# A change to a kernel

A Trainium2 kernel in Tile for eight cores. Each change is traced through the code before it is run; then its result is given, and at the end why.

## The inputs

From the reference program:

~~~python
kernel_name = 'mk_seq_preln_d1_jaxref_r2_728c2d'
_drawn_inputs = setup_float32
def setup_float32(seed: int=0):
    np.random.seed(seed)
    _w = jnp.asarray
    def _L0_attn_setup():
        import jax, jax.numpy as jnp
        import numpy as np
        FP32_EPS = 1.1920929e-07
        def rms_norm(x):
            return x * jax.lax.rsqrt(jnp.mean(x * x, axis=-1, keepdims=True) + FP32_EPS)
        key = jax.random.key(0)
        k1, k2, k3, k4 = jax.random.split(key, 4)
        n_embd, n_qkv = (512, 512)
        B, T = (4, 4096)
        def casted_init(k, out_f, in_f):
            s = 3.0 ** 0.5 * in_f ** (-0.5)
            return jax.random.uniform(k, (out_f, in_f), jnp.float32, -s, s)
        return {'x': jax.random.normal(k1, (B, T, n_embd), jnp.float32), 'w_qkv': casted_init(k2, 3 * n_qkv, n_embd), 'w_swiglu': casted_init(k3, 2 * n_embd, n_qkv), 'w_out': casted_init(k4, n_embd, n_embd)}
    _L0_attn_in = _L0_attn_setup()
    def _L0_ffn_setup():
        import jax, jax.numpy as jnp
        import numpy as np
        E = 8
        K = 2
        B, S, H = (4, 1024, 512)
        key = jax.random.key(0)
        k1, k2, k3 = jax.random.split(key, 3)
        hidden_states = jax.random.normal(k1, (B, S, H), dtype=jnp.float32)
        weight = jax.random.normal(k2, (E, H, H), dtype=jnp.float32) * 0.02
        bias = jnp.zeros((E, H), dtype=jnp.float32)
        router_weight = jax.random.normal(k3, (E, H), dtype=jnp.float32) * 0.01
        router_bias = jnp.zeros((E,), dtype=jnp.float32)
        return {'hidden_states': hidden_states, 'weight': weight, 'bias': bias, 'router_weight': router_weight, 'router_bias': router_bias}
    _L0_ffn_in = _L0_ffn_setup()
    _d = {'L0_attn_x': _L0_attn_in['x'], 'L0_attn_w_qkv': _L0_attn_in['w_qkv'], 'L0_attn_w_swiglu': _L0_attn_in['w_swiglu'], 'L0_attn_w_out': _L0_attn_in['w_out'], 'L0_ffn_weight': _L0_ffn_in['weight'], 'L0_ffn_bias': _L0_ffn_in['bias'], 'L0_ffn_router_weight': _L0_ffn_in['router_weight'], 'L0_ffn_router_bias': _L0_ffn_in['router_bias']}
    _x0 = _d['L0_attn_x']
    _d['L0_attn_x'] = jax.random.normal(jax.random.fold_in(jax.random.key(0), 1), (8, 1024, 512), dtype=_x0.dtype)
    del _x0
    return _d
def setup_float32(seed=0):
    import zlib
    import numpy as np
    out = dict(_drawn_inputs(seed))
    spreads = {'L0_ffn_bias': (0.0, 0.1), 'L0_ffn_router_bias': (0.0, 0.1)}
    factors = {'L0_attn_w_qkv': 2.906}
    for name, (base, spread) in spreads.items():
        noise = np.random.default_rng([zlib.crc32(name.encode()), seed]).standard_normal(out[name].shape)
        drawn = base * np.exp(spread * noise) if base else spread * noise
        out[name] = jnp.asarray(drawn.astype(out[name].dtype))
    for name, factor in factors.items():
        out[name] = (out[name] * factor).astype(out[name].dtype)
    return out
def setup_inputs():
    return {k: jnp.asarray(v).astype(jnp.bfloat16) for k, v in setup_float32(0).items()}
~~~

## The kernel

This version passes the check below. Parts that the changes do not touch are left out, as marked.

~~~python
import numpy as np
import ml_dtypes
from concourse import bass, mybir
from contextlib import ExitStack
from concourse.libnrt import PhysicalAddress
from concourse.replica_groups import get_dma_mask_from_physical, logical_to_physical_core_id
BF = mybir.dt.bfloat16
F32 = mybir.dt.float32
U32 = mybir.dt.uint32
ACT = mybir.ActivationFunctionType
ALU = mybir.AluOpType
ET = mybir.EngineType
D = 512
KC = 4
NT = 8
NE = 8
SPT = (0, 1, 2, 3, 4)
NS = len(SPT)
NJ = 2 * NS + 7
NTR = 2
CAP = NS * 128
LN_EPS = 1e-5
RMS_EPS = 1.1920929e-07
COL = 0.000527
NB = 43
BASE = dict(xn=2, xnT=2, w=2, eq=2, kv=2, y=2, yT=2, sg=1, zT=2, hi=3, lo=1, hiT=3, loT=1, hm=3, ot=2, X=5, XT=2, Y=3, Y1=2, junk=1)
MAXB = {'X': 7, 'XT': 3, 'Y': 3, 'hm': 9, 'ot': 9, 'Y1': 6}
LAT = 0.2
TB = (16.0, 15.0, 28.0, 54.0, 75.0, 81.0, 91.0, 93.0)
NW = 4
TW = 75.0
PC = 340.0
PBA = 85.0
PBB = 90.0
PSL = 10
SLACK = 0.06
ALPHA = 1.5
PR0 = 15.0
PF = 310.0
PB = 50.0
FOFF = (73, 60, 60, 60, 60, 28, 28, 70)
def input_shard_spec():
    return {"L0_attn_x": (("core_a", "core_b", "hbm"), None, None)}
class Plan:
    def __init__(self, caps):
        self.caps = caps
        self.ops = []
        self.last_w = {}
        self.readers = {}
        self.tag = {}
        self.users = {}
        self.fix = {}
    def op(self, eng, dur, fn, r=(), w=(), alloc=(), prio=0.0, after=0.0):
        i = len(self.ops)
        deps = set()
        for key, tag in alloc:
            self.tag[key] = tag
        for k in r:
            deps.update(self.last_w.get(k, ()))
        for k in w:
            deps.update(self.last_w.get(k, ()))
            deps.update(self.readers.get(k, ()))
        for k in w:
            self.last_w[k] = [i]
            self.readers[k] = []
        for k in r:
            self.readers.setdefault(k, []).append(i)
        for k in set(r) | set(w):
            self.users[k] = self.users.get(k, 0) + 1
        deps.discard(i)
        self.ops.append(dict(eng=eng, dur=dur, fn=fn, deps=deps, keys=set(r) | set(w), alloc=[k for k, _ in alloc], prio=prio, after=after))
        return i
    def order(self):
        ops = self.ops
# ... lines 75 to 78 left out
        for i, o in enumerate(ops):
            for d in o["deps"]:
                succ[d].append(i)
        free = {t: [(0.0, j) for j in range(c)] for t, c in self.caps.items()}
        used = {t: 0 for t in BASE}
# ... lines 84 to 86 left out
        for i in range(n - 1, -1, -1):
            bl[i] = ops[i]["dur"] + max([bl[j] + (LAT if ops[j]["eng"] != ops[i]["eng"] else 0.0) for j in succ[i]], default=0.0)
        lastuse = {}
        eng = {}
        ready = [i for i in range(n) if left[i] == 0]
        seq = []
        while ready:
            best = None
            for i in ready:
                o = ops[i]
                s = max(eng.get(o["eng"], 0.0), o["after"])
                for d in o["deps"]:
                    s = max(s, fin[d] + (LAT if ops[d]["eng"] != o["eng"] else 0.0))
                need = {}
                ok = True
# ... lines 102 to 118 left out
                if not ok:
                    continue
                c = (max(s, eng.get(o["eng"], 0.0) + SLACK), ALPHA * o["prio"] - bl[i], i, s)
                if best is None or c < best:
                    best = c
            assert best is not None, ("stuck", [(ops[i]["eng"], ops[i]["alloc"], sorted(ops[i]["keys"], key=str)[:4], ops[i]["prio"]) for i in ready][:20], {k: len(v) for k, v in free.items()})
            _, _, i, s = best
            o = ops[i]
            ready.remove(i)
            e = s + o["dur"]
            fin[i] = e
            eng[o["eng"]] = e
            for k in o["alloc"]:
                t = self.tag[k]
# ... lines 133 to 141 left out
            for k in o["keys"]:
                lastuse[k] = max(lastuse.get(k, 0.0), e)
                users[k] -= 1
                if users[k] == 0 and k in self.tag:
                    t = self.tag[k]
                    if t in BASE:
                        used[t] -= 1
                        t = "B"
                    free[t].append((lastuse[k], self.slot[k]))
            seq.append((s, i))
            for j in succ[i]:
                left[j] -= 1
                if left[j] == 0:
                    ready.append(j)
        assert len(seq) == n
        return [i for _, i in sorted(seq, key=lambda z: z[0])]
def kernel(tc, ins, outs):
    nc = tc.nc
    x_d = ins["L0_attn_x"]
    wqkv_d = ins["L0_attn_w_qkv"]
    wsw_d = ins["L0_attn_w_swiglu"]
    wo_d = ins["L0_attn_w_out"]
    we_d = ins["L0_ffn_weight"]
    be_d = ins["L0_ffn_bias"]
    rw_d = ins["L0_ffn_router_weight"]
    rb_d = ins["L0_ffn_router_bias"]
    out = outs[0]
    p = np.arange(128)
# ... lines 170 to 178 left out
    iota_np[:, 8:8 + 8 * NS] = np.tile(np.arange(NS) * 128.0, 8)
    iota_np[:, 56:] = np.repeat(np.arange(NJ), 8)
    e1 = np.float32(1e-6)
    rows = []
    for _ in range(3):
        b = np.float32(np.asarray(e1).astype(ml_dtypes.bfloat16))
        rows.append(b)
        e1 = np.float32(e1 - b)
    eps_np = np.tile(np.array(rows, np.float32)[:, None], (1, 512)).astype(ml_dtypes.bfloat16)
# ... lines 188 to 191 left out
    CAPS = dict(B=NB, tr=2 * NTR, mm=6 - NTR, X=5, XT=2, Y=3, Y1=2, mk=2, xn=2, xnT=2, junk=1, w=2, eq=2, kv=2, den=1, y=2, yT=2, eg=1, sg=1, zT=2, h=1, hi=3, lo=1,
                hiT=3, loT=1, mb=1, hm=3, ot=2)
    with ExitStack() as st:
# ... lines 195 to 198 left out
        cst = cp.tile([128, 512], BF, name="cst")
        sel = cp.tile([8, 8, 128], BF, name="sel")
        iota_t = cp.tile([128, 56 + NJ * 8], F32, name="iota")
# ... lines 202 to 205 left out
        x_sb = cp.tile([128, NT, D], BF, name="x_sb")
        xall = cp.tile([128, NT, D], F32, name="xall")
        epsr = cp.tile([3, D], BF, name="epsr")
        bc = cp.tile([128, 3], F32, name="bc")
        cst32 = cp.tile([128, 8], F32, name="cst32")
        mhalf = cp.tile([128, 8], F32, name="mhalf")
        every = [cp.tile([128, 8, D], BF, name=f"ev{t}") for t in range(NT)]
        we = cp.tile([128, NE, KC, D], BF, name="we")
        be = cp.tile([8, D], BF, name="be")
        bk = [cp.tile([128, D], BF, name=f"bk{i}") for i in range(NB)]
        rw_n = bk[5]
        rb = cp.tile([1, 8], BF, name="rb")
        wqT = [cp.tile([128, 8, KC, 64], BF, name=f"wqT{j}") for j in range(3)]
        wswT = cp.tile([128, 8, KC, 128], BF, name="wswT")
        woT = cp.tile([128, 8, KC, 64], BF, name="woT")
        dp = st.enter_context(tc.tile_pool(name="dr", bufs=1, space=bass.MemoryType.DRAM))
        Xs = dp.tile([8 * CAP + 7 * 128, D], BF, name="Xs")
        Ys = dp.tile([NJ * 128, D], BF, name="Ys")
        keep = {}
        for t in SPT:
            keep["m0", t] = cp.tile([128, 8], F32, name=f"m0_{t}")
            keep["m1", t] = cp.tile([128, 8], F32, name=f"m1_{t}")
            keep["r", t] = cp.tile([128, 2], F32, name=f"r_{t}")
        nreg = cp.tile([1, 2 * NJ], mybir.dt.int32, name="nreg")
        mine = {}
        rwT = cp.tile([128, KC, 8], BF, name="rwT")
        cw = pp.tile([128, D], F32, name="cw")
        ckv = pp.tile([128, D], F32, name="ckv")
        mmb = [pp.tile([128, D], F32, name=f"mm{i}") for i in range(CAPS["mm"])]
        trb = [pp.tile([128, D], F32, name=f"tr{i}") for i in range(NTR)]
# ... lines 236 to 243 left out
        wq_s = wqkv_d[:, :].rearrange("(j q) d -> q j d", j=3)[bass.ds(pid * 64, 64)]
        wq_n = bk[0:3]
        wsw_n = bk[3]
        wo_n = bk[4]
        for j in (0, 2):
            nc.sync.dma_start(out=wq_n[j][0:64, :], in_=wq_s[:, j])
        nc.scalar.preload_act_table_set("natural_log_exp_and_others")
        nc.sync.dma_start(out=x_sb[:, 1:2], in_=xr[:, 1:2])
# ... lines 252 to 266 left out
        P = Plan(CAPS)
        T = {}
        C = {}
        def wt(key, shape, dt):
            tag = key[0]
            if tag in BASE:
                a = bk[P.slot[key]][:]
                T[key] = a if len(shape) == 2 else a.rearrange("p (a b) -> p a b", a=shape[1])
                return T[key]
            T[key] = wp.tile(shape, dt, name=tag, tag=tag, bufs=CAPS[tag])
            return T[key]
        def ps(key, shape, dt):
            s = P.slot[key]
            if P.tag[key] == "mm":
                a = mmb[s][:]
            else:
                a = trb[s // 2][:, (s % 2) * 256:(s % 2 + 1) * 256]
            n = 1
            for d in shape[1:]:
                n *= d
            if dt is BF:
                a = a.bitcast(BF)
            a = a[0:shape[0], 0:n]
            if len(shape) == 3:
                a = a.rearrange("p (a b) -> p a b", a=shape[1])
            T[key] = a
            return T[key]
        V, S, G, PE = nc.vector, nc.scalar, nc.gpsimd, nc.tensor
        def small(key, shape, dt=F32, bufs=4):
            T[key] = sp.tile(shape, dt, name=key[0], tag=key[0], bufs=bufs)
            return T[key]
        def cost(e, n, x=1.0):
            return {"A": 0.055 + n * 0.000833, "D": 0.07 + n * 0.00104 * x, "G": 0.12 + n * 0.0017 * x, "P": n * COL}[e]
        def transposes(key, src, rows=128):
            t = ps(key, [128, KC, rows], BF)
            idn = ident if rows == 128 else ident[0:rows, 0:rows]
            for k in range(KC):
                PE.transpose(t[:, k, :], src(k), idn)
        def wtrans(nm, src, rows, scale, eng, dst, sem, after, prio):
            key = ("trw", nm)
            idn = ident if rows == 128 else ident[0:rows, 0:rows]
            def tr():
                t = ps(key, [128, KC, rows], BF)
                for k in range(KC):
                    PE.transpose(t[:, k, :], src(k), idn)
            mtag = "Y" if nm[0] == "q" else "XT"
            P.fix["stg", nm] = {("q", 0): 0, ("q", 1): 1, ("q", 2): 2, "sw": 3, "o": 4}[nm]
            P.op("L", 0.0, lambda: None, w=[("stg", nm)], alloc=[(("stg", nm), "X")], prio=-9)
            P.op("P", 0.5, tr, r=[("stg", nm)], w=[key], alloc=[(key, "tr")], after=after, prio=prio)
            def evac():
                mine[nm] = bk[P.slot["mine", nm]][:, 0:KC * rows].rearrange("p (c f) -> p c f", c=KC)
                if eng == "D":
                    V.tensor_scalar(mine[nm], T[key][:], scale, None, ALU.mult)
                else:
                    S.mul(mine[nm], T[key][:], scale)
            P.op(eng, 0.4, evac, r=[key, ("stg", nm)], w=[("mine", nm)], alloc=[(("mine", nm), mtag)], prio=prio)
            def send():
                cc = cc_box[0]
                cc.remote_dma_broadcast_einops(dst[:], mine[nm], remote_sem=cc.sems[sem], repeat="R p c f -> S p R c f")
                cc.wait_inc(cc.sems[sem], 16, acquire=[dst[:]])
            P.op("G", 0.4, send, r=[("mine", nm)], w=[("wsent", nm)], prio=prio)
            P.op("X" + str(nm), 3.5, lambda: None, r=[("wsent", nm)], w=[("w", nm)], prio=prio)
        def rsq_ops(o, i, tmp, eps, r, w, prio, n):
            P.op("D", 0.1, lambda: V.tensor_scalar(tmp(), i(), eps, None, ALU.add), r=r, w=[(w, "t")], prio=prio)
            P.op("G", 0.5 + 0.1 * (n - 1), lambda: G.tensor_tensor(o(), tmp(), mhalf[:, 0:n], ALU.pow), r=[(w, "t")], w=[w], prio=prio)
        def stats(t0, t1, after, prio):
            n = t1 - t0
            mv = cp.tile([128, n, 2], F32, name=f"mv{t0}")
            s = cp.tile([128, 7, n], F32, name=f"st{t0}")
            for t in range(t0, t1):
                def f(t=t):
                    bs = sp.tile([128, 6], F32, name="bs", tag="bs")
                    V.bn_stats(bs[:], x_sb[:, t, :])
                    V.bn_aggr(mv[:, t - t0, :], bs[:])
                P.op("D", 0.8, f, w=[("mv", t)], after=after, prio=prio)
            m, v = mv[:, :, 0], mv[:, :, 1]
            rstd, sc, nms, rp1, nmr = (s[:, i, :] for i in range(5))
            tmp = s[:, 5:7, :]
            def f1():
                V.tensor_scalar(s[:, 6, :], v, 1.0 + RMS_EPS, RMS_EPS * LN_EPS, ALU.mult, ALU.add)
                V.tensor_scalar(s[:, 5, :], v, LN_EPS, None, ALU.add)
            P.op("D", 0.15, f1, r=[("mv", t) for t in range(t0, t1)], w=[("q", t0)], prio=prio)
            P.op("G", 0.5 + 0.2 * n - 0.1, lambda: G.tensor_tensor(s[:, 0:2, :], tmp, mhalf[:, 0:2 * n].rearrange("p (a n) -> p a n", a=2), ALU.pow), r=[("q", t0)], w=[("rst", t0)], prio=prio)
            P.op("D", 0.09, lambda: V.scalar_tensor_tensor(nms, m, -1.0, sc, ALU.mult, ALU.mult), r=[("rst", t0)], w=[("stat", t) for t in range(t0, t1)], prio=prio)
            def f3():
                V.scalar_tensor_tensor(nmr, m, -1.0, rstd, ALU.mult, ALU.mult)
                V.tensor_scalar(rp1, rstd, 1.0, None, ALU.add)
            P.op("D", 0.17, f3, r=[("rst", t0)], w=[("stat2", t) for t in range(t0, t1)], prio=prio + 3)
            for t in range(t0, t1):
                C[t] = [z[:, t - t0:t - t0 + 1] for z in (sc, nms, rp1, nmr)]
        cc_box = []
        shared = [w[:] for w in wqT] + [wswT[:], woT[:]] + [e[:] for e in every]
        cc_box.append(st.enter_context(tc.collective(replica_groups=[list(range(8))], shared_outs=shared, sems=6 + NT)))
        P.fix["rwn",] = 5
        P.op("L", 0.0, lambda: None, w=[("rwn",)], alloc=[(("rwn",), "Y1")], prio=-10)
        P.fix["zero",] = 6
        P.op("L", 0.0, lambda: None, w=[("zero",)], alloc=[(("zero",), "ot")], prio=-10)
        P.fix["stg", "k0"], P.fix["stg", "k1"], P.fix["stg", "k2"], P.fix["stg", "k3"] = 1, 7, 8, 9
        for i, b in enumerate((0, 1, 2, 3)):
            nm = "k%d" % b
            key = ("trw", nm)
            P.op("L", 0.0, lambda: None, w=[("stg", nm)], alloc=[(("stg", nm), "X" if b == 0 else "hm")], prio=-9)
            def trk(b=b, key=key):
                transposes(key, lambda c: wk_n[b][:, c * 128:(c + 1) * 128])
            P.op("P", 0.43, trk, r=[("stg", nm)], w=[key], alloc=[(key, "tr")], after=2.9 + 0.2 * i, prio=-5 + .1 * i)
            def evk(b=b, key=key, i=i):
                o = wqT[1][:, 2 * b:2 * b + 2].rearrange("p r c f -> p c r f")
                a = T[key].rearrange("p c (r f) -> p c r f", r=2)
                (V.tensor_copy if i in (0, 2) else S.copy)(o, a)
            e = "D" if i in (0, 2) else "A"
            P.op(e, 0.35 if e == "D" else 0.48, evk, r=[key, ("stg", nm)], w=[("wk", b)], prio=-4 + .1 * i, after=0 if e == "D" else 3.6)
        for i, j in enumerate((0, 2)):
            wtrans(("q", j), lambda k, j=j: wq_n[j][0:64, k * 128:(k + 1) * 128], 64, -1.0 if j == 0 else 1.0, "DA"[i], wqT[j], j, 3.9 + .6 * i, -12 + 3 * i)
        stats(0, 1, 2.4, -8)
        wtrans("sw", lambda k: wsw_n[:, k * 128:(k + 1) * 128], 128, 1.0, "D", wswT, 3, 5.6, 2)
        wtrans("o", lambda k: wo_n[0:64, k * 128:(k + 1) * 128], 64, 1.0, "A", woT, 4, 5.9, 2.5)
        for i in range(2):
            def warm():
                for _ in range(3 if i < 2 else 2):
                    PE.matmul(cw[:, 0:256], lhsT=ident, rhs=cst[:, 0:256], start=True, stop=True, skip_group_check=True)
            P.op("P", 0.65 if i < 2 else 0.35, warm, w=["warm"], after=5.9 + 0.4 * i, prio=50)
        stats(1, 2, 5.0, 5)
        stats(2, 4, 9.5, 10)
        for j in range(6):
            def ld(j=j):
                if j == 0:
                    G.dma_start(out=x_sb[:, 4:8], in_=xr[:, 4:8])
                elif j == 1:
                    nz = 8 * CAP // 128 + 7
                    G.dma_start(out=Xs[:, :].rearrange("(n p) d -> p n d", p=128), in_=bk[6][:].unsqueeze(1).broadcast_to([128, nz, D]))
                else:
                    G.dma_start(out=we[:, 2 * j - 4:2 * j - 2], in_=we_d[2 * j - 4:2 * j - 2].rearrange("e (k p) n -> p e k n", p=128))
            P.op("G", (0.95, 2.1, 0.95, 0.95, 0.95, 0.95)[j], ld, r=[("wsent", "o"), ("wsent", "sw"), ("zero",)] + [("ldq", i) for i in range(j)], w=[("ld", j), ("ldq", j)], prio=(12, 16, 25, 26, 27, 28)[j])
            if j == 1:
                P.op("zf", 24.0, lambda: None, r=[("ld", 1), ("zero",)], w=[("zf",)], prio=3)
        stats(4, 8, 19, 40)
        P.op("P", 0.15, lambda: transposes(("trw", "rw"), lambda k: rw_n[0:8, k * 128:(k + 1) * 128], 8), r=[("rwn",)], w=[("trw", "rw")], alloc=[(("trw", "rw"), "tr")], after=15, prio=18)
        P.op("D", 0.15, lambda: V.tensor_copy(rwT[:], T["trw", "rw"][:]), r=[("trw", "rw")], w=[("rw",)], prio=18)
        msum = [cp.tile([128, 8], BF, name=f"msum{i}") for i in range(2)]
        def sparse_ops(t, k, pr):
            n = SPT.index(t)
            def rank():
                rk = ps(k("rk"), [128, 8], F32)
                PE.matmul(rk[:], lhsT=tri, rhs=T[k("mk")][:], start=True, stop=(n == 0))
                if n > 0:
                    PE.matmul(rk[:], lhsT=ones, rhs=msum[(n - 1) % 2][:], start=False, stop=True)
            P.op("P", 0.15, rank, r=[k("mk"), ("msum", n - 1)], w=[k("rk")], alloc=[(k("rk"), "tr")], prio=pr(16.2))
            def msum_up():
                if n == 0:
                    V.tensor_copy(msum[0][:], T[k("mk")][:])
                else:
                    V.tensor_tensor(msum[n % 2][:], msum[(n - 1) % 2][:], T[k("mk")][:], ALU.add)
            P.op("D", 0.1, msum_up, r=[k("mk"), ("msum", n - 1)], w=[("msum", n)], prio=pr(16.2))
            def slots():
                r = keep["r", t]
                si = small(k("si"), [128, 2], U32)
                for i, m in enumerate(("m0", "m1")):
                    jk = small(("jk", t, i), [128, 8])
                    V.scalar_tensor_tensor(jk[:], T[k("rk")][:], -1.0, keep[m, t][:], ALU.add, ALU.mult, accum_out=r[:, i:i + 1])
                V.scalar_tensor_tensor(si[:], T[k("ixf")][:], float(CAP), r[:], ALU.mult, ALU.add)
            P.op("D", 0.36, slots, r=[k("rk")], w=[k("si")], prio=pr(PSL))
            for i in range(2):
                def scat(i=i):
                    ins_ = G.indirect_dma_start(out=Xs[:, :], out_offset=bass.IndirectOffsetOnAxis(ap=T[k("si")][:, i:i + 1], axis=0),
                                                in_=T[k("hi")][:], in_offset=None)
                    for o in scats:
                        tc.declare_no_dep(ins_.ins if hasattr(ins_, "ins") else ins_, o, reason="the rows of two scatters are disjoint")
                    scats.append(ins_.ins if hasattr(ins_, "ins") else ins_)
                P.op("G", 1.0, scat, r=[k("si"), k("hi")], w=[("scati", t, i)], prio=pr(PSL + .2))
                P.op("s%d_%d" % (t, i), 2.4, lambda: None, r=[("scati", t, i)], w=[("scat", t, i)], prio=pr(PSL + .2))
        scats = []
        def dispatch_ops():
            pr0 = PR0
            if True:
                def counts():
                    t = ps(("cnt",), [128, 8], F32)
                    PE.matmul(t[:], lhsT=ones, rhs=msum[(NS - 1) % 2][:], start=True, stop=True)
                P.op("P", 0.1, counts, r=[("msum", NS - 1)], w=[("cnt",)], alloc=[(("cnt",), "tr")], prio=0)
            T["nt"] = cp.tile([128, 8], F32, name="nt")
            T["sx"] = cp.tile([128, 8], F32, name="sx")
            T["si_"] = cp.tile([128, 8], F32, name="si_")
            big = cp.tile([128, 8 * NS], F32, name="big")
            cmp_ = cp.tile([1, NJ, 8], F32, name="cmp_")
            cm2 = cp.tile([1, NJ, 8], F32, name="cm2")
            ej = cp.tile([1, 4, NJ], F32, name="ej")
# ... lines 452 to 469 left out
            for i in range(NW):
                def warm(i=i):
                    t = ps(("wm", i), [128, D], F32)
                    for _ in range(2):
                        PE.matmul(t[:, 0:256], lhsT=ident, rhs=cst[:, 0:256], start=True, stop=True, skip_group_check=True)
                P.op("P", 0.27, warm, w=[("wm", i)], alloc=[(("wm", i), "mm")], after=TW + 0.7 * i, prio=200)
            for t in SPT:
                def gidx(t=t):
                    gi = small(("gi", t), [128, 2], U32, bufs=NS)
                    g = small(("gf", t), [128, 2])
                    for i, m in enumerate(("m0", "m1")):
                        jk = small(("jk", t, i + 2), [128, 8])
                        V.scalar_tensor_tensor(jk[:], T["sx"][:], 128.0, keep[m, t][:], ALU.mult, ALU.mult, accum_out=g[:, i:i + 1])
                    V.tensor_tensor(gi[:], g[:], keep["r", t][:], ALU.add)
                P.op("D", 0.36, gidx, r=["sx", ("si", t)], w=[("gi", t)], prio=120, after=PBA)
            allsc = [("scat", t, i) for t in SPT for i in range(2)]
            T["rows"] = {}
            def rows(a, b):
                def vl():
                    _, vs = nc.values_load_multi_w_load_instructions(nreg[0:1, a:b], engines=[ET.SP], min_val=0, max_val=8 * CAP + 6 * 128)
                    T["rows"].update(zip(range(a, b), vs))
                P.op("SP", 0.35 + 0.19 * (b - a), vl, r=[("nreg", 0)] + ([("Xi", a - 2)] if a else []), w=[("rows", i) for i in range(a, b)], prio=pr0 + a - 10)
            for j in range(NJ):
                X, XT, Y = ("X", j), ("XT", j), ("Y", j)
                if j in (0, 5, 8, 11, 14):
                    rows(j, {0: 5, 5: 8, 8: 11, 11: 14, 14: NJ}[j])
                def ldx(j=j):
                    wt(("X", j), [128, D], BF)
                    row = T["rows"][j]
                    nc.sync.dma_start(out=T["X", j][:], in_=Xs[bass.ds(row, 128), :])
                P.op("SP", 0.45, ldx, r=[("rows", j)] + allsc, w=[("Xi", j)], alloc=[(X, "X")], prio=pr0 + j)
                P.op("x%d" % j, 2.0, lambda: None, r=[("Xi", j)], w=[X], prio=pr0 + j)
                def trx(j=j):
                    transposes(("trX", j), lambda c: T["X", j][:, c * 128:(c + 1) * 128])
                P.op("P", cost("P", 512), trx, r=[X], w=[("trX", j)], alloc=[(("trX", j), "tr")], prio=pr0 + j)
                e1, e2 = ("A", "D") if j % 2 else ("D", "A")
                def ev1(j=j, e1=e1):
                    o = wt(("XT", j), [128, KC, 128], BF)
                    (V.tensor_copy if e1 == "D" else S.copy)(o[:], T["trX", j][:])
                P.op(e1, cost(e1, 512) * (1 if e1 == "A" else .6), ev1, r=[("trX", j)], w=[XT], alloc=[(XT, "XT")], prio=pr0 + j)
                def mmj(j=j):
                    er = PE.value_load(nreg[0:1, NJ + j:NJ + j + 1], min_val=0, max_val=7)
                    po = ps(("pj", j), [128, D], F32)
                    for c in range(KC):
                        PE.matmul(po[:], lhsT=T["XT", j][:, c, :], rhs=we[:, bass.ds(er, 1), c, :].rearrange("p o n -> p (o n)"), start=(c == 0), stop=(c == KC - 1))
                P.op("P", cost("P", 2048) - 0.02, mmj, r=[XT, ("nreg", 1)], w=[("pj", j)], alloc=[(("pj", j), "mm")], prio=pr0 + j)
                def ev2(j=j, e2=e2):
                    o = wt(("Y", j), [128, D], BF)
                    (V.tensor_copy if e2 == "D" else S.copy)(o[:], T["pj", j][:])
                P.op(e2, cost(e2, 512), ev2, r=[("pj", j)], w=[Y], alloc=[(Y, "Y")], prio=pr0 + j)
                q_, qe, qd = (nc.gpsimd, "G", 0.92) if j < 12 else (nc.sync, "SP", 0.42)
                P.op(qe, qd, lambda j=j, q_=q_: q_.dma_start(out=Ys[j * 128:(j + 1) * 128, :], in_=T["Y", j][:]), r=[Y], w=[("Ys", j)], prio=pr0 + j)
                P.op("Z%d" % j, 2.0, lambda: None, r=[("Ys", j)], w=[("Yd", j)], prio=pr0 + j)
            for t in SPT:
                def k(nm, *a, t=t):
                    return (nm, t) + a
                pf = PF + 3 * t
                x2 = xall[:, t, :]
                def bias(k=k):
                    po = ps(k("pbi"), [128, D], F32)
                    PE.matmul(po[:], lhsT=T[k("mT")][:], rhs=be[:], start=True, stop=True)
                P.op("P", cost("P", 512), bias, r=[k("mT")], w=[k("pbi")], alloc=[(k("pbi"), "mm")], prio=PB, after=PBB)
                P.op("D", cost("D", 512), lambda k=k, x2=x2: V.tensor_tensor(x2, T[k("pbi")][:], x2, ALU.add), r=[k("pbi")], w=[k("x2")], prio=PB)
                for i in range(2):
                    def gat(t=t, i=i, k=k):
                        if i == 0:
                            d = x_sb[:, t, :]
                        else:
                            d = wt(k("Y1"), [128, D], BF)[:]
                        G.indirect_dma_start(out=d, out_offset=None, in_=Ys[:, :], in_offset=bass.IndirectOffsetOnAxis(ap=T["gi", t][:, i:i + 1], axis=0))
                    P.op("G", 1.0, gat, r=[("gi", t)] + [("Yd", j) for j in range(NJ)], w=[k("gt", i)], alloc=[(k("Y1"), "Y1")] if i else (), prio=pf)
                    P.op("W%d_%d" % (i, t), 2.2, lambda: None, r=[k("gt", i)], w=[k("gd", i)], prio=pf)
                P.op("D", cost("D", 512), lambda t=t, x2=x2: V.tensor_tensor(x2, x2, x_sb[:, t, :], ALU.add), r=[k("gd", 0)], w=[k("x2")], prio=pf)
                def fin(k=k, x2=x2):
                    V.tensor_tensor(wt(k("ot"), [128, D], BF)[:], x2, T[k("Y1")][:], ALU.add)
                P.op("D", cost("D", 512), fin, r=[k("gd", 1), k("x2"), k("Y1")], w=[k("ot")], alloc=[(k("ot"), "ot")], prio=pf)
                send_ops(t, pf)
        def send_ops(t, prio, h=None):
# ... lines 548 to 550 left out
            def send():
                cc = cc_box[0]
                sem = cc.sems[si]
                for arm in tc.SwitchCoreId([ET.Pool], n=128):
                    root = arm.logical - arm.logical % 8
                    phys = [logical_to_physical_core_id(root + r, arm.node_id_4) for r in range(8)]
                    masks = [get_dma_mask_from_physical(phys[r], phys[0]) for r in range(8)]
                    r = arm.logical % 8
                    if r == 0:
                        cc.wait_inc(sem, sum(m.bit_count() for m in masks[1:]), acquire=[every[t][:, :, c0:c1]])
                    else:
                        dst = PhysicalAddress.from_phys(phys[0], node_id=arm.node_id_4)
                        cc.remote_dma(every[t][:, r, c0:c1], T[ok][:], remote_sem=sem, pid=dst.pnc, routing_id=dst.rid, dma_engine_mask=masks[r])
            def store():
                for arm in tc.SwitchCoreId([ET.SP], n=128):
                    if arm.logical % 8 == 0:
                        nc.sync.dma_start(out=out_r[t][:, 1:8, c0:c1], in_=every[t][:, 1:8, c0:c1])
            def own():
                for arm in tc.SwitchCoreId([ET.SP], n=128):
                    if arm.logical % 8 == 0:
                        nc.sync.dma_start(out=out_r[t][:, 0, c0:c1], in_=T[ok][:])
            f = (c1 - c0) / D
            P.op("SP", 0.4, own, r=[ok], w=[("owni", t, h)], prio=prio)
            P.op("o%d%s" % (t, h), 2.0, lambda: None, r=[("owni", t, h), ok], w=[("own", t, h)], prio=prio)
            P.op("Q", 0.36 * f, lambda: None, r=[("owni", t, h)], w=[("own2", t, h)], prio=prio)
            P.op("G", 0.55, send, r=[ok], w=[("sent", t, h)], prio=prio)
            P.op("a%d%s" % (t, h), 2.7, lambda: None, r=[("sent", t, h)], w=[("arr", t, h)], prio=prio)
            P.op("SP", 0.4, store, r=[("arr", t, h)], w=[("sto", t, h)], prio=prio)
            P.op("Q", 2.6 * f, lambda: None, r=[("sto", t, h)], w=[("sto2", t, h)], prio=prio)
        def tile_ops(t):
            b0 = TB[t]
            last = t == NT - 1
            def k(nm, *a):
                return (nm, t) + a
            def pr(o):
                return b0 + o
            P.op("G", 0.75, lambda: G.tensor_scalar(xall[:, t, :], x_sb[:, t, :], C[t][2], C[t][3], ALU.mult, ALU.add),
                 r=[("stat2", t)], w=[k("x2")], prio=pr(5))
            e, E_, du = ("D", V, 0.33) if t <= 1 else ("G", G, 0.75)
            P.op(e, du, lambda: E_.tensor_scalar(wt(k("xn"), [128, D], BF)[:], x_sb[:, t, :], C[t][0], C[t][1], ALU.mult, ALU.add),
                 r=[("stat", t)], w=[k("xn")], alloc=[(k("xn"), "xn")], prio=pr(-3) if t else -10)
            P.op("P", cost("P", 512), lambda: transposes(k("trx"), lambda c: T[k("xn")][:, c * 128:(c + 1) * 128]),
                 r=[k("xn")], w=[k("trx")], alloc=[(k("trx"), "tr")], prio=pr(-2) if t else -10)
            P.op("D", 0.35, lambda: V.tensor_copy(wt(k("xnT"), [128, KC, 128], BF)[:], T[k("trx")][:]),
                 r=[k("trx")], w=[k("xnT")], alloc=[(k("xnT"), "xnT")], prio=pr(-1.5) if t else -10)
            def proj(j):
                pq = ps(k("mm", j), [128, D], F32)
                for c in range(KC):
                    PE.matmul(pq[:].rearrange("p (r f) -> p r f", r=8), lhsT=T[k("xnT")][:, c, :], rhs=wqT[j][:, :, c, :], start=(c == 0), stop=(c == KC - 1))
            def square(j, col):
                junk = wt(k("junk", j), [128, D], BF)
                if j == 1:
                    small(k("ms"), [128, 2])
                S.activation(junk[:], T[k("mm", j)][:], ACT.Square, scale=float(D) ** -0.5, accum_out=T[k("ms")][:, col:col + 1])
            def rr():
                r_ = small(k("rr"), [128, 2])
                S.activation(r_[:], T[k("ms")][:], ACT.Ln, bias=bc[:, 0:1])
                S.activation(r_[:], r_[:], ACT.Exp, scale=-0.5)
            for i, j in enumerate((1, 0)):
                P.op("P", cost("P", 2048), lambda j=j: proj(j), r=[k("xnT")] + ([("w", ("q", j))] if j != 1 else [("wk", b) for b in range(4)]), w=[k("mm", j)],
                     alloc=[(k("mm", j), "mm")], prio=pr(i) if t + i else -10)
                P.op("A", cost("A", 512) + 0.1, lambda j=j: square(j, j), r=[k("mm", j)], w=[k("ms", j), k("junk", j)], alloc=[(k("junk", j), "junk")], prio=pr(1 + i))
            P.op("A", 0.44, rr, r=[k("ms", 0), k("ms", 1)], w=[k("rr")], prio=pr(3))
            P.op("P", cost("P", 2048), lambda: proj(2), r=[k("xnT")] + [("w", ("q", 2))], w=[k("mm", 2)],
                 alloc=[(k("mm", 2), "mm")], prio=pr(2))
            P.op("A", 0.57, lambda: S.activation(wt(k("w"), [128, D], BF)[:], T[k("mm", 1)][:], ACT.Exp, scale=T[k("rr")][:, 1:2]),
                 r=[k("rr"), k("mm", 1)], w=[k("w")], alloc=[(k("w"), "w")], prio=pr(3.5))
            P.op("A", 0.57, lambda: S.activation(wt(k("eq"), [128, D], BF)[:], T[k("mm", 0)][:], ACT.Exp, scale=T[k("rr")][:, 0:1]),
                 r=[k("rr"), k("mm", 0)], w=[k("eq")], alloc=[(k("eq"), "eq")], prio=pr(4))
            P.op("D", cost("D", 512), lambda: V.tensor_tensor(wt(k("kv"), [128, D], BF)[:], T[k("w")][:], T[k("mm", 2)][:], ALU.mult),
                 r=[k("w"), k("mm", 2)], w=[k("kv")], alloc=[(k("kv"), "kv")], prio=pr(4))
            def csum(bank, m, src, first):
                if t == 0 and first:
                    if bank is cw:
                        PE.matmul(cw[:], lhsT=ones[0:3, :], rhs=epsr[:], start=True, stop=True, skip_group_check=True)
                    PE.matmul(bank[:], lhsT=m, rhs=src[:], start=(bank is ckv), stop=True, skip_group_check=True)
                else:
                    PE.matmul(bank[:], lhsT=m, rhs=src[:], start=False, stop=True, skip_group_check=True)
            P.op("P", cost("P", 512), lambda: csum(cw, tri, T[k("w")], True), r=[k("w")], w=["cw"], prio=pr(4.5))
            P.op("P", cost("P", 512), lambda: csum(ckv, tri, T[k("kv")], True), r=[k("kv")], w=["ckv"], prio=pr(5))
            P.op("D", cost("D", 512), lambda: V.scalar_tensor_tensor(wt(k("den"), [128, D], F32)[:], T[k("eq")][:], 1.0, cw[:], ALU.add, ALU.mult),
                 r=[k("eq"), "cw"], w=[k("den")], alloc=[(k("den"), "den")], prio=pr(5.5))
            P.op("A", 0.58, lambda: S.activation(T[k("den")][:], T[k("den")][:], ACT.Ln, scale=2.0 ** -20), w=[k("den")], prio=pr(6))
            P.op("A", 0.58, lambda: S.activation(T[k("den")][:], T[k("den")][:], ACT.Exp, scale=-1.0, bias=bc[:, 1:2]), w=[k("den")], prio=pr(6.5))
            P.op("D", cost("D", 512), lambda: V.tensor_tensor(wt(k("y"), [128, D], BF)[:], ckv[:], T[k("den")][:], ALU.mult),
                 r=["ckv", k("den")], w=[k("y")], alloc=[(k("y"), "y")], prio=pr(7))
            if not last:
                P.op("P", cost("P", 512), lambda: csum(cw, ctri, T[k("w")], False), r=[k("w")], w=["cw"], prio=pr(9))
                P.op("P", cost("P", 512), lambda: csum(ckv, ctri, T[k("kv")], False), r=[k("kv")], w=["ckv"], prio=pr(9))
            P.op("P", cost("P", 512), lambda: transposes(k("try"), lambda c: T[k("y")][:, c * 128:(c + 1) * 128]),
                 r=[k("y")], w=[k("try")], alloc=[(k("try"), "tr")], prio=pr(7.5))
            P.op("D", 0.35, lambda: V.tensor_copy(wt(k("yT"), [128, KC, 128], BF)[:], T[k("try")][:]),
                 r=[k("try")], w=[k("yT")], alloc=[(k("yT"), "yT")], prio=pr(8))
            def gu(nm, base):
                pg = ps(k(nm), [128, KC, 128], F32)
                for f in range(4):
                    for c in range(KC):
                        PE.matmul(pg[:, f, :], lhsT=wswT[:, base + f, c, :], rhs=T[k("yT")][:, c, :], start=(c == 0), stop=(c == KC - 1))
            P.op("P", cost("P", 2048), lambda: gu("g", 4), r=[k("yT")] + [("w", "sw")], w=[k("g")], alloc=[(k("g"), "mm")], prio=pr(8.5))
            P.op("P", cost("P", 2048), lambda: gu("u", 0), r=[k("yT")] + [("w", "sw")], w=[k("u")], alloc=[(k("u"), "mm")], prio=pr(9.5))
            P.op("A", cost("A", 512), lambda: S.activation(wt(k("eg"), [128, KC, 128], F32)[:], T[k("g")][:], ACT.Exp, scale=-1.0),
                 r=[k("g")], w=[k("eg")], alloc=[(k("eg"), "eg")], prio=pr(9.6))
            P.op("D", 0.34, lambda: V.tensor_scalar(T[k("eg")][:], T[k("eg")][:], 1e18, None, ALU.min), w=[k("eg")], prio=pr(10))
# ... lines 654 to 656 left out
            P.op("D", cost("D", 512), lambda: V.tensor_tensor(T[k("sg")][:], T[k("sg")][:], T[k("g")][:], ALU.mult), r=[k("g")], w=[k("sg")], prio=pr(11.5))
            P.op("D", cost("D", 512), lambda: V.tensor_tensor(wt(k("zT"), [128, KC, 128], BF)[:], T[k("sg")][:], T[k("u")][:], ALU.mult),
                 r=[k("u"), k("sg")], w=[k("zT")], alloc=[(k("zT"), "zT")], prio=pr(12))
            def attn():
                pa = ps(k("at"), [128, D], F32)
                for c in range(KC):
                    PE.matmul(pa[:].rearrange("p (r f) -> p r f", r=8), lhsT=T[k("zT")][:, c, :], rhs=woT[:, :, c, :], start=(c == 0), stop=(c == KC - 1))
            P.op("P", cost("P", 2048), attn, r=[k("zT")] + [("w", "o")], w=[k("at")], alloc=[(k("at"), "mm")], prio=pr(12.5))
            x2 = xall[:, t, :]
            def res2():
                V.scalar_tensor_tensor(x2, T[k("at")][:], 1.0, x2, ALU.mult, ALU.add, accum_out=small(k("sm"), [128, 1])[:])
            P.op("D", cost("D", 512), res2, r=[k("at")], w=[k("x2"), k("sm")], prio=pr(13))
            P.op("D", 0.08, lambda: V.tensor_scalar(small(k("nm"), [128, 1])[:], T[k("sm")][:], -1.0 / D, None, ALU.mult), r=[k("sm")], w=[k("nm")], prio=pr(13.2))
            def sqx():
                junk = wt(k("junk", 5), [128, D], BF)
                S.activation(junk[:], x2, ACT.Square, bias=T[k("nm")][:], accum_out=small(k("ss"), [128, 1])[:])
            P.op("A", 0.66, sqx, r=[k("x2"), k("nm")], w=[k("ss"), k("junk", 5)], alloc=[(k("junk", 5), "junk")], prio=pr(13.5))
            def rs_add():
                V.tensor_scalar(small(k("rt"), [128, 1])[:], T[k("ss")][:], 1.0 / D, LN_EPS, ALU.mult, ALU.add)
            def rs_pow():
                G.tensor_tensor(small(k("rs"), [128, 1])[:], T[k("rt")][:], mhalf[:, 0:1], ALU.pow)
            P.op("D", 0.08, rs_add, r=[k("ss")], w=[k("rt")], prio=pr(13.6))
            P.op("G", 0.51, rs_pow, r=[k("rt")], w=[k("rs")], prio=pr(13.8))
            P.op("D", 0.46, lambda: V.tensor_scalar(wt(k("h"), [128, D], F32)[:], x2, T[k("nm")][:], T[k("rs")][:], ALU.add, ALU.mult),
                 r=[k("x2"), k("rs"), k("nm")], w=[k("h")], alloc=[(k("h"), "h")], prio=pr(14))
# ... lines 682 to 684 left out
            for i, (nm, src) in enumerate((("hiT", "hi"), ("loT", "lo"))):
                P.op("P", cost("P", 512), lambda nm=nm, src=src: transposes(k("tr" + nm), lambda c: T[k(src)][:, c * 128:(c + 1) * 128]),
                     r=[k(src)], w=[k("tr" + nm)], alloc=[(k("tr" + nm), "tr")], prio=pr(14.6 + .4 * i))
                P.op("A", cost("A", 512), lambda nm=nm: S.copy(wt(k(nm), [128, KC, 128], BF)[:], T[k("tr" + nm)][:]),
                     r=[k("tr" + nm)], w=[k(nm)], alloc=[(k(nm), nm)], prio=pr(14.8 + .4 * i))
            def logits():
                pl = ps(k("pl"), [128, 8], F32)
                for nm, s0 in (("hiT", True), ("loT", False)):
                    for c in range(KC):
                        PE.matmul(pl[:], lhsT=T[k(nm)][:, c, :], rhs=rwT[:, c, :], start=(s0 and c == 0), stop=False)
                PE.matmul(pl[:], lhsT=ones[0:1, :], rhs=rb[:], start=False, stop=True)
            P.op("P", 0.35, logits, r=[k("hiT"), k("loT"), ("rw",)], w=[k("pl")], alloc=[(k("pl"), "tr")], prio=pr(15.5))
            def top():
                lg = T[k("pl")]
# ... lines 699 to 706 left out
                mk = wp.tile([128, 8], BF, name="mk", tag="mk", bufs=2)
# ... lines 708 to 715 left out
            def maskT():
                pm = ps(k("pm"), [8, 128], BF)
                PE.transpose(pm[:], T[k("mk")][:], ident)
            P.op("P", 0.1, maskT, r=[k("mk")], w=[k("pm")], alloc=[(k("pm"), "tr")], prio=pr(16.2))
            P.op("D", 0.15, lambda: V.tensor_copy(small(k("mT"), [8, 128], BF, bufs=NS + 1)[:], T[k("pm")][:]), r=[k("pm")], w=[k("mT")], prio=pr(16.4))
            def pbc(hf):
                pb = ps(k("pb", hf), [128, 4, 128], F32)
                for e in range(4):
                    PE.matmul(pb[:, e, :], lhsT=sel[:, hf * 4 + e, :], rhs=T[k("mT")][:], start=True, stop=True)
            def mbc(hf):
                if hf == 0:
                    wt(k("mb"), [128, 8, 128], BF)
                S.copy(T[k("mb")][:, hf * 4:hf * 4 + 4, :], T[k("pb", hf)][:])
            if t in SPT:
                sparse_ops(t, k, pr)
                return
            for hf in range(2):
                P.op("P", cost("P", 512), lambda hf=hf: pbc(hf), r=[k("mT")], w=[k("pb", hf)], alloc=[(k("pb", hf), "mm")], prio=pr(16.6 + hf * .2))
                P.op("A", cost("A", 512), lambda hf=hf: mbc(hf), r=[k("pb", hf)], w=[k("mb")], alloc=[(k("mb"), "mb")] if hf == 0 else (), prio=pr(16.8 + hf * .2))
            F = FOFF[t]
            halves = ((0, 0, 256), (1, 256, 512)) if last else ((None, 0, D),)
            for h, c0, c1 in halves:
                po_k, ot_k = (k("po"), k("ot")) if h is None else (k("po", h), k("ot", h))
                def moe(e, po_k=po_k, c0=c0, c1=c1):
                    if e == 0:
                        po = ps(po_k, [128, c1 - c0], F32)
                        PE.matmul(po[:], lhsT=T[k("mT")][:], rhs=be[:, c0:c1], start=True, stop=False)
                    po = T[po_k]
                    for c in range(KC):
                        PE.matmul(po[:], lhsT=T[k("hm", e)][:, c, :], rhs=we[:, e, c, c0:c1], start=False, stop=(e == NE - 1 and c == KC - 1))
                for e in range(NE):
                    if not h:
                        P.op("D", 0.35, lambda e=e: V.tensor_tensor(wt(k("hm", e), [128, KC, 128], BF)[:], T[k("hiT")][:], T[k("mb")][:, e:e + 1, :].broadcast_to([128, KC, 128]), ALU.mult),
                             r=[k("hiT"), k("mb")], w=[k("hm", e)], alloc=[(k("hm", e), "hm")], prio=pr(F + e * 2 - 2))
                    P.op("P", (cost("P", 2048) + (cost("P", 512) if e == 0 else 0)) * (c1 - c0) / D, lambda e=e, moe=moe: moe(e), r=[k("hm", e), k("mT")], w=[po_k],
                         alloc=[(po_k, "mm")] if e == 0 else (), prio=pr(F + e * 2 + (h or 0) * 16), after=30.0)
                def fin(po_k=po_k, ot_k=ot_k, c0=c0, c1=c1):
                    V.tensor_tensor(wt(ot_k, [128, D], BF)[:, 0:c1 - c0], T[po_k][:], x2[:, c0:c1], ALU.add)
                    T[ot_k] = T[ot_k][:, 0:c1 - c0]
# ... lines 755 to 761 left out
        st.enter_context(tc.manual_schedule(engines={ET.PE, ET.Activation, ET.DVE, ET.Pool, ET.SP}))
# ... lines 763 to 765 left out
~~~

## The check

Each version is built for the chip and then run in the instruction-level simulator with its race detector on. The run must end, and the outputs must be finite and agree with the reference within bounds. A version can fail by a data race, a semaphore race, a deadlock, NaN or inf, wrong values, a read of memory that it has not written, or a refusal by the build. The simulator fills memory that was never written with NaN and refuses most reads of bytes that still belong to an earlier tile. Tile gives a tile its slot at its first write; tiles of one tag take their slots in the order in which the code first writes them, while other ready work may be reordered; a deadlock over slots is found when the kernel is built.

## Change 1, to the kernel above

~~~diff
--- before.py
+++ after.py
@@ -312,14 +312,14 @@
             mtag = "Y" if nm[0] == "q" else "XT"
             P.fix["stg", nm] = {("q", 0): 0, ("q", 1): 1, ("q", 2): 2, "sw": 3, "o": 4}[nm]
             P.op("L", 0.0, lambda: None, w=[("stg", nm)], alloc=[(("stg", nm), "X")], prio=-9)
-            P.op("P", 0.5, tr, r=[("stg", nm)], w=[key], alloc=[(key, "tr")], after=after, prio=prio)
+            P.op("P", 0.25 if rows == 64 else 0.43, tr, r=[("stg", nm)], w=[key], alloc=[(key, "tr")], after=after, prio=prio)
             def evac():
                 mine[nm] = bk[P.slot["mine", nm]][:, 0:KC * rows].rearrange("p (c f) -> p c f", c=KC)
                 if eng == "D":
                     V.tensor_scalar(mine[nm], T[key][:], scale, None, ALU.mult)
                 else:
                     S.mul(mine[nm], T[key][:], scale)
-            P.op(eng, 0.4, evac, r=[key, ("stg", nm)], w=[("mine", nm)], alloc=[(("mine", nm), mtag)], prio=prio)
+            P.op(eng, 0.27 if rows == 64 else 0.34, evac, r=[key, ("stg", nm)], w=[("mine", nm)], alloc=[(("mine", nm), mtag)], prio=prio)
             def send():
                 cc = cc_box[0]
                 cc.remote_dma_broadcast_einops(dst[:], mine[nm], remote_sem=cc.sems[sem], repeat="R p c f -> S p R c f")
@@ -362,21 +362,26 @@
         P.fix["zero",] = 6
         P.op("L", 0.0, lambda: None, w=[("zero",)], alloc=[(("zero",), "ot")], prio=-10)
         P.fix["stg", "k0"], P.fix["stg", "k1"], P.fix["stg", "k2"], P.fix["stg", "k3"] = 1, 7, 8, 9
+        evs = []
         for i, b in enumerate((0, 1, 2, 3)):
             nm = "k%d" % b
             key = ("trw", nm)
             P.op("L", 0.0, lambda: None, w=[("stg", nm)], alloc=[(("stg", nm), "X" if b == 0 else "hm")], prio=-9)
             def trk(b=b, key=key):
                 transposes(key, lambda c: wk_n[b][:, c * 128:(c + 1) * 128])
-            P.op("P", 0.43, trk, r=[("stg", nm)], w=[key], alloc=[(key, "tr")], after=2.9 + 0.2 * i, prio=-5 + .1 * i)
+            P.op("P", 0.43, trk, r=[("stg", nm)], w=[key], alloc=[(key, "tr")], after=(3.3, 3.7, 4.6, 5.0)[i], prio=-300 + i)
             def evk(b=b, key=key, i=i):
                 o = wqT[1][:, 2 * b:2 * b + 2].rearrange("p r c f -> p c r f")
                 a = T[key].rearrange("p c (r f) -> p c r f", r=2)
-                (V.tensor_copy if i in (0, 2) else S.copy)(o, a)
+                ins_ = (V.tensor_copy if i in (0, 2) else S.copy)(o, a)
+                ins_ = ins_.ins if hasattr(ins_, "ins") else ins_
+                for q_ in evs:
+                    tc.declare_no_dep(ins_, q_, reason="the columns of two row blocks are disjoint")
+                evs.append(ins_)
             e = "D" if i in (0, 2) else "A"
-            P.op(e, 0.35 if e == "D" else 0.48, evk, r=[key, ("stg", nm)], w=[("wk", b)], prio=-4 + .1 * i, after=0 if e == "D" else 3.6)
+            P.op(e, 0.35 if e == "D" else 0.48, evk, r=[key, ("stg", nm)], w=[("wk", b)], prio=-250 + i, after=0 if e == "D" else 3.6)
         for i, j in enumerate((0, 2)):
-            wtrans(("q", j), lambda k, j=j: wq_n[j][0:64, k * 128:(k + 1) * 128], 64, -1.0 if j == 0 else 1.0, "DA"[i], wqT[j], j, 3.9 + .6 * i, -12 + 3 * i)
+            wtrans(("q", j), lambda k, j=j: wq_n[j][0:64, k * 128:(k + 1) * 128], 64, -1.0 if j == 0 else 1.0, "DA"[i], wqT[j], j, 4.1 + .7 * i, -400 + 3 * i)
         stats(0, 1, 2.4, -8)
         wtrans("sw", lambda k: wsw_n[:, k * 128:(k + 1) * 128], 128, 1.0, "D", wswT, 3, 5.6, 2)
         wtrans("o", lambda k: wo_n[0:64, k * 128:(k + 1) * 128], 64, 1.0, "A", woT, 4, 5.9, 2.5)
@@ -588,11 +593,11 @@
                  r=[("stat2", t)], w=[k("x2")], prio=pr(5))
             e, E_, du = ("D", V, 0.33) if t <= 1 else ("G", G, 0.75)
             P.op(e, du, lambda: E_.tensor_scalar(wt(k("xn"), [128, D], BF)[:], x_sb[:, t, :], C[t][0], C[t][1], ALU.mult, ALU.add),
-                 r=[("stat", t)], w=[k("xn")], alloc=[(k("xn"), "xn")], prio=pr(-3) if t else -10)
+                 r=[("stat", t)], w=[k("xn")], alloc=[(k("xn"), "xn")], prio=pr(-3) if t else -350)
             P.op("P", cost("P", 512), lambda: transposes(k("trx"), lambda c: T[k("xn")][:, c * 128:(c + 1) * 128]),
-                 r=[k("xn")], w=[k("trx")], alloc=[(k("trx"), "tr")], prio=pr(-2) if t else -10)
+                 r=[k("xn")], w=[k("trx")], alloc=[(k("trx"), "tr")], prio=pr(-2) if t else -350)
             P.op("D", 0.35, lambda: V.tensor_copy(wt(k("xnT"), [128, KC, 128], BF)[:], T[k("trx")][:]),
-                 r=[k("trx")], w=[k("xnT")], alloc=[(k("xnT"), "xnT")], prio=pr(-1.5) if t else -10)
+                 r=[k("trx")], w=[k("xnT")], alloc=[(k("xnT"), "xnT")], prio=pr(-1.5) if t else -350)
             def proj(j):
                 pq = ps(k("mm", j), [128, D], F32)
                 for c in range(KC):
@@ -608,7 +613,7 @@
                 S.activation(r_[:], r_[:], ACT.Exp, scale=-0.5)
             for i, j in enumerate((1, 0)):
                 P.op("P", cost("P", 2048), lambda j=j: proj(j), r=[k("xnT")] + ([("w", ("q", j))] if j != 1 else [("wk", b) for b in range(4)]), w=[k("mm", j)],
-                     alloc=[(k("mm", j), "mm")], prio=pr(i) if t + i else -10)
+                     alloc=[(k("mm", j), "mm")], prio=pr(i) if t + i else -350)
                 P.op("A", cost("A", 512) + 0.1, lambda j=j: square(j, j), r=[k("mm", j)], w=[k("ms", j), k("junk", j)], alloc=[(k("junk", j), "junk")], prio=pr(1 + i))
             P.op("A", 0.44, rr, r=[k("ms", 0), k("ms", 1)], w=[k("rr")], prio=pr(3))
             P.op("P", cost("P", 2048), lambda: proj(2), r=[k("xnT")] + [("w", ("q", 2))], w=[k("mm", 2)],
~~~

### Trace

1. The diff, in order.
- `wtrans`: the modelled time of `tr` becomes 0.25 or 0.43, and of `evac` 0.27 or 0.34. Same tags ("tr", "Y"/"XT"), same bodies.
- A new Python list `evs`.
- `trk`: `after` becomes (3.3, 3.7, 4.6, 5.0), priority -300+i. It writes "tr" slots in PSUM.
- `evk`: keeps the instruction and calls `tc.declare_no_dep` against every earlier `evk`; priority -250+i. It reads "tr" PSUM and writes `wqT[1]`.
- `wtrans(("q", j))`: `after` 4.1 and 4.8, priorities -400 and -397.
- Tile 0: `xn`, `trx`, `xnT` and the first `proj` take priority -350.

2. Can the new durations and priorities lose a dependency? `Plan.op` builds `deps` from `r` and `w`, and the diff changes neither. `dur`, `prio` and `after` choose the start `s` and the order `seq`, and do not enter `deps`. An op enters `ready` only when `left[j] == 0`, so a producer is always placed before its consumer. Semaphores on real tiles come from the instructions, not from these estimates. This closes on the ready-list rule.

3. Can the new order make `order` stick? The early "tr" users are k0 to k3, q0, q2, tile 0's `trx`, then sw and o, with four slots. Each transpose is followed by an evacuation that needs no other "tr" slot. The evacuations of k0..k3 allocate nothing; those of q0 and q2 take "Y", which has 3. `xnT` takes its own tag with 2. No cycle shows in the printed lines. Part of `order` is left out (102 to 118, 133 to 141), so the slot-picking rule itself is unseen.

4. Do the sends stay sound? `evac` for q0 reads `T[key]` and writes `mine[nm]` in a `bk` buffer; `send` reads it with `r=[("mine", nm)]` and waits 16 on `cc.sems[sem]` with `acquire=[dst[:]]`. Semaphore indices 0, 2, 3, 4 remain distinct per name. Nothing in these lines changed except time.

5. Are the declared columns disjoint? `wqT[1]` is [128, 8, 4, 64] bf16. `wqT[1][:, 2 * b:2 * b + 2]` spans 2·256 = 512 elements: b=0 gives 0..511, b=1 gives 512..1023, b=2 gives 1024..1535, b=3 gives 1536..2047. The stated reason holds for the SBUF writes. `proj(1)` reads all of it; no edge from an `evk` to that matmul is declared away, because `evs` holds only `evk` instructions.

6. Does the handle exist? `ins_ = ins_.ins if hasattr(ins_, "ins") else ins_` is the form `scat` uses. At trip i=0 `evs` is empty; at i=1 one pair is declared, at i=2 two, at i=3 three: six pairs in all. Pairs (0,2) and (1,3) each stay on one engine.

7. Is the output the only memory that two `evk`s touch? No: `a = T[key].rearrange(...)` reads PSUM. `ps` gives `trb[s // 2][:, (s % 2) * 256:(s % 2 + 1) * 256]`. Each `trb[i]` is [128, 512] fp32, 2048 bytes, one bank. Slots 0 and 1 are the halves of one bank, slots 2 and 3 of the other. All 128 partitions are read, so every quadrant is shared. The engines alternate: `V.tensor_copy if i in (0, 2) else S.copy`. The Trainium skill's PSUM page says that two different engines on one bank and quadrant collide, ScalarE read against VectorE read included, even at disjoint columns. Tile orders such a same-bank pair by an edge between the two instructions, and that is the pair named in `declare_no_dep`. The reason string covers the SBUF columns only.

8. Does some other edge order `evk` 0 against `evk` 1? Start times by the model: `trk` 0 runs 3.3 to 3.73. `trk` 1 (after 3.7) starts at 3.73 and ends at 4.16. `evk` 0 on D can start at 3.73 + 0.2 = 3.93, and `evk` 1 on A at 4.16 + 0.2 = 4.36. `seq` sorts by start: `trk` 0, `trk` 1, `evk` 0, `evk` 1. If k0 and k1 share a bank, `trk` 1 (PE write) precedes `evk` 0 in the order, so `evk` 0 waits for it, and so does `evk` 1. Both are then released by the same PE completion, on two engines, with nothing between them. The edge that would have put `evk` 1 behind `evk` 0 is the one declared away.

9. Do k0 and k1 share a bank? They are the first "tr" users: rw waits until 15, q0 until 4.1, and tile 0's `trx` sits behind stats that begin at 2.4 and last 0.8 on D, then the Pool pow and `xn`. `free` for "tr" starts as (0.0, 0), (0.0, 1), (0.0, 2), (0.0, 3). Taking the smallest gives slots 0 and 1, both `trb[0]`; taking from the end gives 3 and 2, both `trb[1]`. Some other choice could separate them, and the deciding lines of `order` are left out.

10. The other cross-engine pairs. `trk` 2 is held to 4.6, after `evk` 1's start at 4.36, so in a shared bank PE would wait for `evk` 1 first; that orders `evk` 2 behind it. For k2 and k3, q2 (priority -397) beats k3 when both are ready near 5.09, so `trk` 3 starts near 5.34, after `evk` 2 at about 5.29; a shared bank is again ordered through PE. The exposed pair is therefore (0, 1).

11. Tile 0's moved ops. `xn` still reads `("stat", 0)`, `trx` reads `xn`, `xnT` reads `trx`, and `proj(1)` lists `("wk", b)` for b = 0..3. Neither operands nor engines change, so these close on their `r` lists.

12. Weighing. Steps 2 to 6 and 11 close. What stays open is the VectorE read of k0's half against the ScalarE read of k1's half of one PSUM bank, where the declaration drops the only edge found. It depends on unseen slot picking, but both plain pick orders give the same bank, and the emitted order leaves the two reads concurrent. The forecast is a PSUM bank conflict, reported as a race, with a pass remaining possible if the slots fall in different banks.

Verdict before the run: it fails with a data race (chance of passing: 40 in 100).

### Result

The version failed with a data race.

~~~text
concourse.bass_interp.WorkerRaceCondition: Worker process crashed during simulation: 1 (exit code 1), 2 (exit code 1), 3 (exit code 1), 4 (exit code 1), 5 (exit code 1), 7 (exit code 1), 8 (exit code 1)
Worker 1 raised bass_rust.PsumBankConflict: PSUM bank conflict (core 0): Activation READ(tr0_205) and the earlier DVE READ(tr0_205) both use PSUM bank 6, partitions 0-31, and nothing orders them: the earlier instruction is DVE instruction #10 and engine Activation is only synchronized with DVE instructions through #0. Two engines may not access one 2048-byte PSUM bank within the same 32-partition quadrant at the same time, reads included and whether or not their bytes overlap (here partitions 0-127 on DVE and 0-127 on Activation): the bank is one single-ported RAM per partition and the hardwar [cut]
Prior Instruction I-271 : DVE TensorCopy wait:S[PE_88]>=8 out=[dt.bfloat16@wqT1_174_set:[[2048, 128], [64, 4], [256, 2], [1, 64]]] in=[dt.bfloat16@tr0_205_set:[[1024, 128], [1, 512]]]  update:S[DVE_88]++1 layer=timed_kernel
Current Instruction I-277 : ACT TensorCopy wait:S[PE_88]>=8 out=[dt.bfloat16@wqT1_174_set+512:[[2048, 128], [64, 4], [256, 2], [1, 64]]] in=[dt.bfloat16@tr0_205_set+512:[[1024, 128], [1, 512]]]  update:S[Activation_88]++1 layer=timed_kernel
Prior Instruction Traceback:
File "kernel.py", line 769, in kernel
P.ops[i]["fn"]()
File "kernel.py", line 376, in evk
ins_ = (V.tensor_copy if i in (0, 2) else S.copy)(o, a)
~~~

## Trying a fix

Steps 7 to 9 already found this fault. The message's two reads of `tr0_205`, DVE at column 0 and Activation at +512, are `evk` 0 and `evk` 1 on PSUM bank 6. Both wait only for `PE_88` at 8. The edge was removed by `tc.declare_no_dep`. One repair is to keep it wherever `P.slot[key] // 2` is equal.

~~~diff
--- before.py
+++ after.py
@@ -376,7 +376,9 @@
                 ins_ = (V.tensor_copy if i in (0, 2) else S.copy)(o, a)
                 ins_ = ins_.ins if hasattr(ins_, "ins") else ins_
-                for q_ in evs:
-                    tc.declare_no_dep(ins_, q_, reason="the columns of two row blocks are disjoint")
-                evs.append(ins_)
+                bank = P.slot[key] // 2
+                for q_, qb in evs:
+                    if qb != bank:
+                        tc.declare_no_dep(ins_, q_, reason="the columns of two row blocks are disjoint, and so are the PSUM banks")
+                evs.append((ins_, bank))
             e = "D" if i in (0, 2) else "A"
             P.op(e, 0.35 if e == "D" else 0.48, evk, r=[key, ("stg", nm)], w=[("wk", b)], prio=-250 + i, after=0 if e == "D" else 3.6)
~~~

`ps` picks the bank by the same `s // 2`, so every pair of evacuations in one bank regains its edge, while pairs in different banks share neither PSUM nor columns of `wqT[1]`. `P.slot` is filled before any `evk` runs. The restored edges point forward in the emitted order, so no cycle arises, and no memory is added. The remaining risk is another conflict in the reordered start that the first report hid; a pass is likelier. Chance of passing: 84 in 100.

The patched version passed the check.

The run confirms that keeping the edge for pairs with equal `bank` clears the reported conflict and shows no second fault; nothing was run on a chip. This cures the fault. Given up is the declaration for same-bank pairs, so such evacuations on two engines cannot overlap. The only other printed `declare_no_dep`, in `scat`, needs no mending for this fault: its scatters are DMAs issued from Pool and have no PSUM operand.

## Why change 1 failed

The rule that decides the case is in the message and on the Trainium skill's PSUM page: two engines may not use one bank and quadrant at once, reads included. Before the change, the edge that Tile draws between two engines' accesses to one bank ordered these evacuations.

The result on a chip would be harmed: that page reports an error status and mostly wrong data for ScalarE and VectorE reads that collide.

The trace in hindsight. Steps 7 to 9 decided it. The result settles step 9's doubt: the pair took slots 0 and 1. That step rested on left-out slot picking, as it said.

Step 4 is wrong that `send` waits 16: `cc.wait_inc` only declares that count, and this core's later reads and writes of `dst` wait for it. Its verdict that the sends are unchanged stands, and the failure does not turn on it. Steps 8 and 10 use modelled times, which fit the reported pair but were not measured for the others. Step 10 passes over tile 0's `trx`, which has priority -350 against k3's -297, and its orderings for the later pairs depend on unseen slots, so its claim that only (0, 1) is exposed remains a guess. The pass of the patched version does not settle it, because the patch keeps the edge for any same-bank pair.

To carry over. When a change declares two instructions independent, check every operand of both, sources too: a reason about disjoint SBUF columns does not cover PSUM inputs in one bank and quadrant that VectorE and ScalarE read with no other edge between them.
